# A change to a kernel

A Trainium2 kernel in Tile. Each change is traced through the code before it is run; then its result is given, and at the end why.

## The inputs

The reference program's inputs, by name, type and shape:

~~~text
x: float32 [6250, 128]
src: int32 [206250]
dst: int32 [206250]
edge_type_9: int32 [206250]
L0_gnn_W: float32 [128, 128]
L0_gnn_b: float32 [128]
L1_gnn_W_msg: float32 [128, 128]
L1_gnn_b_msg: float32 [128]
L1_gnn_edge_embed: float32 [9, 128]
L1_gnn_W_ih: float32 [384, 128]
L1_gnn_W_hh: float32 [384, 128]
L1_gnn_b_ih: float32 [384]
L1_gnn_b_hh: float32 [384]
~~~

## The kernel

This version passes the check below. Parts that the changes do not touch are left out, as marked.

~~~python
import itertools
from contextlib import ExitStack
import concourse.bass as bass
import concourse.tile as tile
from concourse import mybir
from concourse.bass import ds
from concourse.masks import make_identity
from concourse._compat import with_exitstack
F32 = mybir.dt.float32
BF16 = mybir.dt.bfloat16
F32R = mybir.dt.float32r
I32 = mybir.dt.int32
I16 = mybir.dt.int16
AF = mybir.ActivationFunctionType
ALU = mybir.AluOpType
AX = mybir.AxisListType
PSUM = bass.MemoryType.PSUM
DRAM = bass.MemoryType.DRAM
P = 128
N = 6250
NB = 49
NP = NB * P
H = 128
TYPES = 9
E = 206250
GT = 16
NG = 101
NT = NG * GT
CB = 7
NCH = NB // CB
EPS = 1e-5
HALF = P // 2
WP = 125
WB = 25
ROWS = 3
GB = 4
NW = NP // 2
TW = 32
SPAN = 32
CODES = NB + 1
DC = 2 * P
FRONT = [(0, P)] + [(d, DC) for d in range(P, NP, DC)]
HP = 7
SPL = 3
LEVELS = 4
BY_ACT = (0, 2, 4, 6)
NARROW = 1
BACK = [(0, 3 * P)] + [(d, min(4 * P, NP - d)) for d in range(3 * P, NP, 4 * P)]
def spread(n, k):
    return [n * (i + 1) // k for i in range(k)]
def general(tc, bad_i, x, src, dst, etype, w0T, b0, wmsgT, b_msg, emb, wihT, whhT, b_ih, b_hh, out):
# ... lines 52 to 55 left out
    with tc.If(bad), ExitStack() as ctx:
        dram = ctx.enter_context(tc.tile_pool(name="g_dram", bufs=1, space=DRAM))
        one = ctx.enter_context(tc.tile_pool(name="g_one", bufs=1))
        psp = ctx.enter_context(tc.tile_pool(name="g_ps", bufs=1, space=PSUM))
        xg = dram.tile([NP, H], F32, name="xg")
        hg = dram.tile([NP, H], F32, name="hg")
        table = dram.tile([NP, H], F32, name="table_g")
        outg = dram.tile([NP, H], F32, name="outg")
        counts = dram.tile([NP, TYPES], F32, name="counts_g")
        ident = one.tile([P, P], F32, name="g_ident")
        make_identity(nc, ident)
        ones = one.tile([P, P], F32, name="g_ones")
        nc.vector.memset(ones, 1.0)
        eps = one.tile([P, 1], F32, name="g_eps")
        nc.vector.memset(eps, EPS)
        iota = one.tile([P, P], F32, name="g_iota")
        nc.gpsimd.iota(iota, pattern=[[1, P]], base=0, channel_multiplier=0,
                       allow_small_or_imprecise_dtypes=True)
        starts = one.tile([P, NB], F32, name="g_starts")
        nc.gpsimd.iota(starts, pattern=[[P, NB]], base=0, channel_multiplier=0,
                       allow_small_or_imprecise_dtypes=True)
        w0 = one.tile([P, H], F32, name="g_w0")
        wmsg = one.tile([P, H], F32, name="g_wmsg")
        wih = one.tile([P, 3 * H], F32, name="g_wih")
        whh = one.tile([P, 3 * H], F32, name="g_whh")
        rows_b = one.tile([1, 5 * H], F32, name="g_rows_b")
        bhh_row = one.tile([1, 2 * H], F32, name="g_bhh_row")
        emb_sb = one.tile([TYPES, H], F32, name="g_emb")
        bmsg_sb = one.tile([TYPES, H], F32, name="g_bmsg")
        for to, of in (
            (w0, w0T),
            (wmsg, wmsgT),
            (wih, wihT),
            (whh, whhT),
            (rows_b[:, : 3 * H], b_ih.unsqueeze(0)),
# ... lines 91 to 99 left out
        zero = one.tile([P, H], F32, name="g_zero")
# ... lines 101 to 103 left out
        deg = one.tile([P, NB], F32, name="g_deg")
        nc.vector.memset(deg, 0.0)
        low_i = one.tile([P, GT], I32, name="g_low_i")
        idx = one.tile([P, GT], I32, name="g_idx")
        to_i = one.tile([P, GT], I32, name="g_to_i")
        typ_i = one.tile([P, GT], I32, name="g_typ_i")
        val = one.tile([P, GT], F32, name="g_val")
        hot = one.tile([P, GT, P], F32, name="g_hot")
        hot_n = one.tile([P, GT, NB], F32, name="g_hot_n")
        def one_hot(to, values, n):
            nc.vector.tensor_tensor(
                to,
                values.unsqueeze(2).to_broadcast([P, GT, n]),
                iota[:, :n].unsqueeze(1).to_broadcast([P, GT, n]),
                ALU.is_equal,
            )
        with tc.For_i(0, NG) as g:
# ... lines 121 to 127 left out
            ps = psp.tile([P, NB], F32, name="g_deg_ps")
# ... lines 129 to 131 left out
        norm = one.tile([P, NB], F32, name="g_norm")
        nc.vector.tensor_scalar(norm, deg, 1.0, None, op0=ALU.max)
        nc.scalar.activation(norm, norm, AF.Sqrt)
        nc.vector.reciprocal(norm, norm)
        xb = one.tile([P, H], F32, name="g_xb")
        f = one.tile([P, H], F32, name="g_f")
        st = one.tile([P, 6], F32, name="g_st")
        mv = one.tile([P, 2], F32, name="g_mv")
        rstd = one.tile([P, 1], F32, name="g_rstd")
        def layernorm():
            nc.vector.bn_stats(st, xb)
            nc.vector.bn_aggr(mv, st)
            nc.scalar.activation(rstd, mv[:, 1:2], AF.Sqrt, bias=eps)
            nc.vector.reciprocal(rstd, rstd)
            nc.vector.tensor_scalar(f, xb, mv[:, 0:1], 0.0, op0=ALU.subtract, op1=ALU.max)
            nc.vector.tensor_scalar(f, f, rstd, None, op0=ALU.mult)
# ... lines 148 to 152 left out
        rows = one.tile([P, GT, H], F32, name="g_rows")
        acc = one.tile([P, P], F32, name="g_acc")
        tacc = one.tile([P, TYPES], F32, name="g_tacc")
        hot_t = one.tile([P, GT, TYPES], F32, name="g_hot_t")
        def sums_to(w, of, types):
# ... lines 158 to 160 left out
            with tc.For_i(0, NG) as g:
# ... lines 162 to 172 left out
                ps = psp.tile([P, P], F32, name="g_acc_ps")
# ... lines 174 to 176 left out
                if types:
# ... lines 178 to 180 left out
                    pt = psp.tile([P, TYPES], F32, name="g_typ_ps")
# ... lines 182 to 184 left out
        with tc.For_i(0, NB) as w:
# ... lines 186 to 188 left out
            ps = psp.tile([P, H], F32, name="g_l0_ps")
# ... lines 190 to 196 left out
        cnt = one.tile([P, TYPES], F32, name="g_cnt")
        cntT = one.tile([TYPES, P], F32, name="g_cntT")
        hT = one.tile([P, P], F32, name="g_hT")
        msg = one.tile([P, P], F32, name="g_msg")
        rz = one.tile([P, 2 * H], F32, name="g_rz")
        n = one.tile([P, H], F32, name="g_n")
        with tc.For_i(0, NB) as w:
# ... lines 204 to 207 left out
            pt = psp.tile([P, P], F32, name="g_turn")
            nc.tensor.transpose(pt[:TYPES, :], cnt, ident)
            nc.vector.tensor_copy(cntT, pt[:TYPES, :])
            pm = psp.tile([P, P], F32, name="g_msg_ps")
# ... lines 212 to 214 left out
            ph = psp.tile([P, P], F32, name="g_turn")
            nc.tensor.transpose(ph, f, ident)
            nc.vector.tensor_copy(hT, ph)
            pg = psp.tile([P, 4 * H], F32, name="g_gates")
# ... lines 219 to 251 left out
):
# ... lines 253 to 255 left out
    const = ctx.enter_context(tc.tile_pool(name="const", bufs=1))
    early = ctx.enter_context(ExitStack())
    dram = ctx.enter_context(tc.tile_pool(name="dram", bufs=1, space=DRAM))
    flat = dram.tile([NT + 1, 2 * 4 * HALF], I16, name="flat")
    types_d = dram.tile([SPL * TYPES, NP], BF16, name="types_d")
    adj_d = [dram.tile([P, NB, n], BF16, name=f"adj_d{c}") for c, (_, n) in enumerate(BACK)]
    ident = const.tile([P, P], F32, name="ident")
    make_identity(nc, ident)
    ident_b = const.tile([P, P], BF16, name="ident_b")
    nc.vector.tensor_copy(ident_b, ident)
    ones = const.tile([P, P], F32, name="ones")
    nc.vector.memset(ones, 1.0)
    eps = const.tile([P, 1], F32, name="eps")
    nc.vector.memset(eps, EPS)
    iota = const.tile([P, P + 1], BF16, name="iota")
    nc.gpsimd.iota(iota, pattern=[[1, P + 1]], base=0, channel_multiplier=0,
                   allow_small_or_imprecise_dtypes=True)
    iota_1 = const.tile([P, P], BF16, name="iota_1")
    nc.vector.tensor_copy(iota_1, iota[:, 1:])
    xs = const.tile([P, NB, H], F32, name="xs")
    rstd = const.tile([P, NB], F32, name="rstd")
    sh = const.tile([P, NB], F32, name="sh")
    b0_b = const.tile([P, H], F32, name="b0_b")
    w0_sb = const.tile([P, H], F32, name="w0_sb")
    bih = const.tile([P, 3], F32, name="bih")
    bhh = const.tile([P, 3], F32, name="bhh")
    brz = const.tile([P, 2], F32, name="brz")
    emb_s = const.tile([SPL * TYPES, H], BF16, name="emb_s")
    reach = const.tile([P, NB], F32, name="reach")
    leave = const.tile([P, NB, len(BACK)], F32, name="leave")
    once = early.enter_context(tc.tile_pool(name="once", bufs=1))
    lo_t = once.tile([P, NW, 2], BF16, name="lo_t")
    code_t = once.tile([P, NW, 2], BF16, name="code_t")
    for t in (lo_t, code_t):
        nc.vector.memset(t[:, WP * WB :, :], 0.0)
    hot = [early.enter_context(tc.tile_pool(name="hot_a", bufs=1))]
    turns = itertools.count()
    def one_hot(to, twice, of):
        n, m = to.shape[1:]
        nc.vector.tensor_tensor(
            to.rearrange("p j (k t) -> p j k t", t=2),
            twice.unsqueeze(2).to_broadcast([P, n, m // 2, 2]),
            of[:, :m].rearrange("p (k t) -> p k t", t=2).unsqueeze(1).to_broadcast([P, n, m // 2, 2]),
            ALU.is_equal,
        )
    def hots(w0, place=None):
        if place is None:
            pool = hot[next(turns) % 2]
            hot_l = pool.tile([P, TW, P], BF16, name="hot_l")
            hot_c = pool.tile([P, TW, CODES], BF16, name="hot_c")
        else:
            hot_l = place[:, : TW * P].rearrange("p (t n) -> p t n", n=P)
            hot_c = place[:, TW * P : TW * (P + CODES)].rearrange("p (t n) -> p t n", n=CODES)
        one_hot(hot_l, lo_t[:, w0 : w0 + TW, :], iota)
        one_hot(hot_c, code_t[:, w0 : w0 + TW, :], iota_1)
        return hot_l, hot_c
    def run(steps, n):
        for _ in range(n):
            if next(steps, "end") == "end":
                return
    work = early.enter_context(tc.tile_pool(name="work", bufs=2, reuse_waits="tile"))
    adj_odd = early.enter_context(tc.tile_pool(name="adj_odd", bufs=1, reuse_waits="tile"))
    first_place = adj_odd.tile([P, NB, DC], BF16, name="adj").rearrange("p n d -> p (n d)")
    adj_first = first_place[:, : NB * P].rearrange("p (n d) -> p n d", d=P)
    with tc.tile_pool(name="pro", bufs=1) as pro, tc.manual_schedule(engines={mybir.EngineType.DVE}):
        look = ExitStack()
        raw = look.enter_context(tc.tile_pool(name="raw", bufs=1, side="right"))
        pps = look.enter_context(tc.tile_pool(name="turn_ps", bufs=6, space=PSUM))
        dps = look.enter_context(tc.tile_pool(name="row_ps", bufs=1, space=PSUM))
        heads = pro.tile([NG, GT], I32, name="heads")
        dst_i = raw.tile([P, NT], I32, name="dst_i")
        src_i = raw.tile([P, NT], I32, name="src_i")
        typ_i = raw.tile([P, NT], I32, name="typ_i")
        nc.sync.dma_start(out=heads, in_=dst[0, :].rearrange("(g t) -> g t", t=GT))
        nc.sync.dma_start(out=dst_i, in_=dst)
        nc.scalar.dma_start(out=src_i, in_=src)
        nc.sync.dma_start(out=typ_i, in_=etype)
        nc.vector.memset(xs[:, full, :], 0.0)
        for c in range(NCH):
            lo, hi = c * CB, min((c + 1) * CB, full)
            nc.sync.dma_start(
                out=xs[:, lo:hi, :], in_=x[lo * P : hi * P, :].rearrange("(b p) f -> p b f", p=P)
            )
        nc.sync.dma_start(out=xs[:tail, full, :], in_=x[full * P : N, :])
        emb_bmsg = work.tile([P, DC // P, H], F32, name="y", bufs=1)
        emb_f, bmsg_f = emb_bmsg[:TYPES, 0, :], emb_bmsg[:TYPES, 1, :]
        starts = raw.tile([NG, P], F32, name="starts")
        nc.gpsimd.iota(starts, pattern=[[2 * WB, P]], base=0, channel_multiplier=0,
                       allow_small_or_imprecise_dtypes=True)
        nodes = pro.tile([P, WB], F32, name="nodes")
        nc.gpsimd.iota(nodes, pattern=[[2, WB]], base=0, channel_multiplier=2 * WB,
                       allow_small_or_imprecise_dtypes=True)
        one_b = pro.tile([P, 1], BF16, name="one_b")
        nc.vector.memset(one_b, 1.0)
        less = raw.tile([NG, GT, P], BF16, name="less")
# ... lines 351 to 356 left out
        base_ps = dps.tile([P, 1], F32, name="base_ps")
        for j in range(GT):
            nc.tensor.matmul(base_ps, less[:, j, :], one_b[:NG, :], start=(j == 0), stop=(j == GT - 1))
        base = pro.tile([P, 1], F32, name="base")
        nc.vector.tensor_scalar(base, base_ps, 1.0, float(NT - SPAN + 1), op0=ALU.max, op1=ALU.min)
        nc.vector.tensor_scalar(base, base, -1.0, None, op0=ALU.add)
        base_i = pro.tile([P, 2], I32, name="base_i")
        for h in range(2):
            nc.vector.tensor_scalar(base_i[:, h : h + 1], base, float(h * HALF * NT), None, op0=ALU.add)
        span = pro.tile([P, 2, SPAN], I32, name="span")
        for h in range(2):
            nc.gpsimd.indirect_dma_start(
                out=span[:, h, :],
                out_offset=None,
                in_=dst.rearrange("p t -> (p t)").unsqueeze(1),
                in_offset=bass.IndirectOffsetOnAxis(ap=base_i[:, h : h + 1], axis=0),
            )
        nc.vector.tensor_scalar(base, base, 2.0, -1.0, op0=ALU.mult, op1=ALU.add)
        dst_f = raw.tile([P, NT], F32, name="dst_f")
        nc.scalar.copy(dst_f, dst_i)
        low_i = raw.tile([P, NT], I32, name="low_i")
        nc.vector.tensor_scalar(low_i, src_i, P - 1, None, op0=ALU.bitwise_and)
        low_b = raw.tile([P, NT], BF16, name="low_b")
        nc.scalar.copy(low_b, low_i)
        nc.vector.tensor_scalar(src_i, src_i, 7, None, op0=ALU.logical_shift_right)
        code_b = raw.tile([P, NT], BF16, name="code_b")
        nc.vector.tensor_copy(code_b, src_i)
        typ_b = raw.tile([P, NT], BF16, name="typ_b")
        nc.vector.tensor_scalar(typ_b, typ_i, 0.0, float(TYPES - 1), op0=ALU.max, op1=ALU.min)
        row_i = pro.tile([P, WB], I32, name="row_i")
        nc.vector.memset(row_i, 0.0)
        pick = raw.tile([WB, 2 * WP - WB], F32, name="pick")
        nc.gpsimd.memset(pick, 0.0)
        nc.gpsimd.tensor_copy(pick[:, WP - WB : WP], ident[:WB, :WB])
        is_less = raw.tile([P, WB, 2 * SPAN], BF16, name="is_less")
        row = pro.tile([P, WB], F32, name="row")
        def search():
            nc.vector.tensor_tensor(
                is_less,
                span.rearrange("p h t -> p (h t)").unsqueeze(1).to_broadcast([P, WB, 2 * SPAN]),
                nodes.unsqueeze(2).to_broadcast([P, WB, 2 * SPAN]),
                ALU.is_lt,
            )
        def search_sums():
            nc.vector.tensor_reduce(row, is_less, AX.X, ALU.add)
            nc.vector.tensor_scalar(row, row, base, 0.0, op0=ALU.add, op1=ALU.max)
            nc.vector.tensor_scalar(row, row, float(4 * HALF), None, op0=ALU.mult)
        st = pro.tile([P, NB, 6], F32, name="st")
        stats_left = iter(range(NB))
        def stats(n):
            for b in itertools.islice(stats_left, n):
                nc.vector.bn_stats(st[:, b, :], xs[:, b, :])
        def last_of_search():
            split = WP // WB
            row_ps = dps.tile([P, P], F32, name="row_ps")
            nc.tensor.transpose(row_ps[:WB, :], row, ident)
            row_t = raw.tile([WB, P], F32, name="row_t")
            nc.vector.tensor_copy(row_t, row_ps[:WB, :])
            stats(11)
            row2_ps = dps.tile([P, P], F32, name="row_ps")
            for r in range(split):
                nc.tensor.matmul(
                    row2_ps[:WP, :WB],
                    pick[:, WP - WB - r * WB : 2 * WP - WB - r * WB],
                    row_t[:, r:WP:split],
                    start=(r == 0),
                    stop=(r == split - 1),
                )
            nc.vector.tensor_copy(row_i[:WP, :], row2_ps[:WP, :WB])
        turned = raw.tile([P, NT // P + 1, 2, 4, HALF], I16, name="turned")
        for k0 in range(0, NT // P + 1, 4):
            k1 = min(k0 + 4, NT // P + 1)
            n = min(P, NT - k0 * P)
            for i, given in enumerate((dst_f, code_b, typ_b, low_b)):
                ps = pps.tile([P, 4, P], F32, name="turn")
                for k in range(k0, k1):
                    n = min(P, NT - k * P)
                    cols = slice(k * P, k * P + n)
                    nc.tensor.matmul(
                        ps[:n, k - k0, :],
                        given[:, cols],
                        ident if given is dst_f else ident_b,
                        start=True,
                        stop=True,
                    )
                to = turned[:n, k0:k1, :, i, :]
                halves = ps[:n, : k1 - k0, :].rearrange("p k (h j) -> p k h j", h=2)
                if i in (1, 2):
                    nc.vector.tensor_scalar(to, halves, 1.0, None, op0=ALU.add)
                else:
                    nc.scalar.copy(to, halves)
            if k0 == 0:
                stats(8)
            if k0 == 4:
                search()
            if k0 == 8:
                search_sums()
            if n == P:
                nc.sync.dma_start(
                    out=flat[k0 * P : k1 * P, :].rearrange("(k p) e -> p k e", p=P),
                    in_=turned[:, k0:k1].rearrange("p k h f e -> p k (h f e)"),
                )
            else:
                nc.sync.dma_start(out=flat[k0 * P : NT, :], in_=turned[:n, k0].rearrange("p h f e -> p (h f e)"))
        last_of_search()
        far = raw.tile([1, 4 * P], I16, name="far")
        nc.gpsimd.memset(far, -2.0)
        nc.sync.dma_start(out=flat[NT : NT + 1, :], in_=far)
        look.close()
        tab1_p = early.enter_context(tc.tile_pool(name="tab1_p", bufs=1, side="right"))
        tab1 = [
            tab1_p.tile([P, SPL, CB, H], BF16, name=f"tab1_{q}")
            if q < NARROW
            else tab1_p.tile([P, 2, CB, H], F32R, name=f"tab1_{q}")
            for q in range(NCH)
        ]
        look = ExitStack()
        wnd = look.enter_context(tc.tile_pool(name="wnd", bufs=2))
        pps = look.enter_context(tc.tile_pool(name="turn_ps", bufs=5, space=PSUM))
        tps = look.enter_context(tc.tile_pool(name="sums_ps", bufs=2, space=PSUM))
        dps = look.enter_context(tc.tile_pool(name="deg_ps", bufs=1, space=PSUM))
# ... lines 478 to 484 left out
        mine = [pro.tile([P, WB * ROWS, 2], I16, name=f"mine{d}") for d in range(2)]
        for d in range(2):
            nc.gpsimd.iota(mine[d].rearrange("p (b r) t -> p b r t", r=ROWS),
                           pattern=[[2 * WP, WB], [0, ROWS], [0, 2]], base=d, channel_multiplier=2,
                           allow_small_or_imprecise_dtypes=True)
        rows3 = SPL * TYPES
        both = 32 + rows3
        first_level = TYPES - LEVELS
        levels = pro.tile([P, LEVELS], F32, name="levels")
        nc.gpsimd.iota(levels, pattern=[[-2, LEVELS]], base=-2 * first_level - 1, channel_multiplier=0,
                       allow_small_or_imprecise_dtypes=True)
        nc.gpsimd.tensor_scalar(levels, levels, 0.5, None, op0=ALU.mult)
        sel = pro.tile([P, TYPES, both], BF16, name="sel")
        nc.gpsimd.memset(sel, 0.0)
        top = pro.tile([1, both], BF16, name="top")
        nc.gpsimd.memset(top, 0.0)
        for d in range(2):
            half = slice(d * HALF, (d + 1) * HALF)
            for k in range(TYPES):
                at = 32 * d + k
                last = at + 2 * TYPES + 1
                nc.gpsimd.memset(sel[half, k, at:last:TYPES], 1.0 if k < first_level else 0.5)
                if k > first_level:
                    nc.gpsimd.memset(sel[half, k, at - 1 : last - 1 : TYPES], -0.5)
            nc.gpsimd.memset(top[:, 32 * d + TYPES - 1 : 32 * d + rows3 : TYPES], float(HALF // 2))
        ones_b = pro.tile([TYPES, GB * WP], BF16, name="ones_b")
        nc.gpsimd.memset(ones_b, 1.0)
        counts_p = look.enter_context(tc.tile_pool(name="counts_p", bufs=1, side="right"))
        counts = counts_p.tile([rows3, NW, 2], BF16, name="counts")
        nc.gpsimd.memset(counts[:, WP * WB :, :], 0.0)
        stats(NB)
        mean = once.tile([P, NB], F32, name="mean")
        apart = pro.tile([P, NB], F32, name="apart")
        dev = once.tile([P, NB], F32, name="dev")
        nc.vector.tensor_sub(apart, st[:, :, 1], st[:, :, 4])
        nc.vector.tensor_add(dev, st[:, :, 2], st[:, :, 5])
        nc.vector.tensor_mul(apart, apart, apart)
        nc.vector.scalar_tensor_tensor(dev, apart, float(H // 4), dev, op0=ALU.mult, op1=ALU.add)
        nc.vector.tensor_scalar(dev, dev, 1.0 / H, EPS, op0=ALU.mult, op1=ALU.add)
        nc.vector.tensor_add(mean, st[:, :, 1], st[:, :, 4])
        nc.vector.tensor_add(brz, bih[:, :2], bhh[:, :2])
        nc.vector.tensor_add(emb_f, emb_f, bmsg_f)
        terms = pro.tile([TYPES, SPL, H], BF16, name="terms")
# ... lines 528 to 533 left out
        groups = [(b, min(GB, WB - b)) for b in range(0, WB, GB)]
        typ_of = {}
        def fetch(b0_, nb):
            got = wnd.tile([P, GB, ROWS, 4, HALF], I16, name="got")
            for b in range(nb):
                nc.gpsimd.indirect_dma_start(
                    out=got[:, b].rearrange("p r f j -> p (r f j)"),
                    out_offset=None,
                    in_=edges_flat,
                    in_offset=bass.IndirectOffsetOnAxis(ap=row_i[:, b0_ + b : b0_ + b + 1], axis=0),
                )
            typ_of[b0_] = wnd.tile([P, GB * WP], BF16, name="typ")
            w0_ = b0_ * WP
            turns_ = {i: pps.tile([P, 4, P], F32, name="turn") for i in (1, 0, 2)}
            n = nb * ROWS
            g = got[:, :nb].rearrange("p b r f j -> p (b r) f j")
            inside = wnd.tile([P, 2, GB * ROWS, HALF], BF16, name="inside", bufs=1)
            fields = wnd.tile([P, GB * ROWS, 3, 2, HALF], BF16, name="fields")
            for d in range(2):
                nc.vector.tensor_tensor(
                    inside[:, d, :n].rearrange("p a (j t) -> p a j t", t=2),
                    g[:, :, 0, :].rearrange("p a (j t) -> p a j t", t=2),
                    mine[d][:, b0_ * ROWS : b0_ * ROWS + n].unsqueeze(2).to_broadcast([P, n, HALF // 2, 2]),
                    ALU.is_equal,
                )
            for d in range(2):
                nc.vector.tensor_tensor(
                    fields[:, :n, :, d, :],
                    g[:, :, 1:, :],
                    inside[:, d, :n].unsqueeze(2).to_broadcast([P, n, 3, HALF]),
                    ALU.mult,
                )
            for i in (1, 0, 2):
                for b in range(nb):
                    for r in range(ROWS):
                        nc.tensor.matmul(
                            turns_[i][:, b, :],
                            fields[:, b * ROWS + r, i].rearrange("p d j -> p (d j)"),
                            ident_b,
                            start=(r == 0),
                            stop=(r == ROWS - 1),
                        )
            for i in (1, 0, 2):
                ws = turns_[i][:, :nb, :WP]
                if i == 1:
                    nc.scalar.copy(typ_of[b0_][:, : nb * WP].rearrange("j (b p) -> j b p", p=WP), ws)
                else:
                    to = (code_t, None, lo_t)[i][:, w0_ : w0_ + nb * WP, :]
                    nc.scalar.copy(
                        to.rearrange("j (b p) t -> j b p t", p=WP), ws.unsqueeze(3).to_broadcast([P, nb, WP, 2])
                    )
        def count(b0_, nb):
            n = nb * WP
            typ = typ_of.pop(b0_)[:, :n]
            sums_t = tps.tile([P, 512], F32, name="sums")
            for k in range(TYPES):
                if k < first_level:
                    m = wnd.tile([P, GB * WP], BF16, name="m_dve", bufs=6)
                    nc.vector.tensor_scalar(m[:, :n], typ, float(1 + k), None, op0=ALU.is_equal)
                else:
                    m = wnd.tile([P, GB * WP], BF16, name="m_act", bufs=4)
                    nc.scalar.activation(m[:, :n], typ, AF.Sign, bias=levels[:, k - first_level : k - first_level + 1])
                nc.tensor.matmul(sums_t[:both, :n], sel[:, k, :], m[:, :n], start=(k == 0), stop=False)
            nc.tensor.matmul(sums_t[:both, :n], top, ones_b[:1, :n], start=False, stop=True)
            for d in (0, 1):
                nc.scalar.copy(counts[:, b0_ * WP : b0_ * WP + n, d], sums_t[32 * d : 32 * d + rows3, :n])
        def degrees(c):
            blocks = slice(c * CB, (c + 1) * CB)
            deg = dps.tile([P, CB], F32, name="deg")
            for k in range(CB):
                w = (c * CB + k) * P // 2
                nc.tensor.matmul(
                    deg[:, k : k + 1],
                    counts[:TYPES, w : w + P // 2, :].rearrange("t w d -> t (w d)"),
                    ones_b[:, :1],
                    start=True,
                    stop=True,
                )
            nc.vector.scalar_tensor_tensor(
                scale[:, blocks], deg, 1.0, dev[:, blocks], op0=ALU.max, op1=ALU.mult
            )
            nc.vector.tensor_copy(reach[:, blocks], deg)
            nc.scalar.activation(scale[:, blocks], scale[:, blocks], AF.Sqrt)
        scale = once.tile([P, NB], F32, name="scale")
        shift_ = once.tile([P, NB], F32, name="shift_")
        f_of = {}
        def rows_of(c):
            blocks = slice(c * CB, (c + 1) * CB)
            nc.vector.reciprocal(scale[:, blocks], scale[:, blocks])
            nc.vector.scalar_tensor_tensor(
                shift_[:, blocks], mean[:, blocks], -0.5, scale[:, blocks], op0=ALU.mult, op1=ALU.mult
            )
            if c < NCH - 2:
                f_of[c] = wnd.tile([P, CB, H], F32, name="f1", bufs=1)
            else:
                place = wnd.tile([P, GB * ROWS, 3, 2, HALF], BF16, name="fields")
                place = place.rearrange("p a f d j -> p (a f d j)")[:, : 2 * CB * H]
                f_of[c] = place.bitcast(F32).rearrange("p (b f) -> p b f", f=H)
            for k in range(CB):
                b = c * CB + k
                to, of, by, add = f_of[c][:, k, :], xs[:, b, :], scale[:, b : b + 1], shift_[:, b : b + 1]
                if c >= NCH - 3:
                    nc.scalar.activation(to, of, AF.Identity, bias=add, scale=by)
                else:
                    nc.vector.tensor_scalar(to, of, by, add, op0=ALU.mult, op1=ALU.add)
        def terms_of(c):
            f, tab = f_of.pop(c), tab1[c]
            nc.vector.tensor_scalar(tab[:, 0], f, 0.0, None, op0=ALU.max)
            if c < NARROW:
                nc.vector.scalar_tensor_tensor(f, f, 0.0, tab[:, 0], op0=ALU.max, op1=ALU.subtract)
                nc.vector.tensor_copy(tab[:, 1], f)
                nc.vector.tensor_tensor(tab[:, 2], f, tab[:, 1], ALU.subtract)
            else:
                nc.vector.scalar_tensor_tensor(
                    tab[:, 1], f, 0.0, tab[:, 0].bitcast(F32), op0=ALU.max, op1=ALU.subtract
                )
        for i in range(NCH):
            if i >= 3:
                degrees(i - 3)
            fetch(*groups[i])
            if i >= 1:
                count(*groups[i - 1])
            if i >= 3:
                rows_of(i - 3)
                terms_of(i - 3)
        degrees(NCH - 3)
        count(*groups[NCH - 1])
        rows_of(NCH - 3)
        degrees(NCH - 2)
        early_hots = [hots(0)]
        rows_of(NCH - 2)
        degrees(NCH - 1)
        early_hots.append(hots(TW, first_place[:, NB * P :]))
        rows_of(NCH - 1)
        for c in (NCH - 3, NCH - 2, NCH - 1):
            terms_of(c)
        nc.sync.dma_start(out=types_d, in_=counts.rearrange("p w d -> p (w d)"))
        look.close()
    accp = ctx.enter_context(tc.tile_pool(name="acc_ps", bufs=2, space=PSUM, reuse_waits="tile"))
    def sums(nd, tables, pieces_of):
        acc = accp.tile([P, 512], F32, name="acc")
        twice = nd == P
        def steps():
            for q, tab in enumerate(tables):
                a = pieces_of(q)
                for i in range(HP):
                    for s in range(tab.shape[1]):
                        nc.tensor.matmul(
                            acc[:, : 2 * P].rearrange("f (t n) -> f t n", t=2) if twice else acc[:, :nd],
                            tab[:, s, i, :],
                            a[:, i, :P].unsqueeze(1).to_broadcast([P, 2, P]) if twice else a[:, i, :nd],
                            start=(q == 0 and i == 0 and s == 0),
                            stop=(q == len(tables) - 1 and i == HP - 1 and s == tab.shape[1] - 1),
                        )
                        yield
        return acc, steps()
    hot.append(early.enter_context(tc.tile_pool(name="hot_b", bufs=1)))
    with tc.tile_pool(name="adj_even", bufs=1, reuse_waits="tile") as adj_even, tc.tile_pool(
        name="wide1", bufs=3, reuse_waits="tile"
    ) as wide1p, tc.tile_pool(
        name="ev_ps", bufs=3, space=PSUM, reuse_waits="tile"
    ) as evp, tc.manual_schedule(
        engines={mybir.EngineType.PE, mybir.EngineType.Activation, mybir.EngineType.DVE}
    ):
        def build(adj, batch, parts):
            hot_l, hot_c = batch
            made = []
            for part in parts:
                ps = evp.tile([P, 2, 512], F32, name="ev")
                for j in range(8):
                    t = part * 8 + j
                    for d in range(2):
                        half = slice(d * HALF, (d + 1) * HALF)
                        nc.tensor.matmul(
                            ps[:, d, j * NB : (j + 1) * NB],
# ... lines 709 to 712 left out
                        )
                made.append((part, ps))
            for part, ps in made:
                nc.scalar.copy(
# ... lines 717 to 719 left out
        def first_layer(c, acc):
# ... lines 721 to 723 left out
            r = work.tile([P, DC], F32, name="rl", bufs=1)
# ... lines 725 to 731 left out
            y = work.tile([P, DC // P, H], F32, name="y", bufs=1)
# ... lines 733 to 735 left out
            st = work.tile([P, DC // P, 6], F32, name="st2")
            mv = work.tile([P, DC // P, 2], F32, name="mv2", bufs=3)
# ... lines 738 to 746 left out
        RUN = 32
        cast_at = {0: (1, 2), 2: (3,), 3: (4,), 4: (5,), 5: (6,)}
        TOTAL = (NARROW * SPL + (NCH - NARROW) * 2) * HP
        ROUNDS = DC // RUN
# ... lines 751 to 754 left out
        before, late = None, iter(())
        NC = len(FRONT)
        for c in range(NC + 1):
# ... lines 758 to 766 left out
            if c < NC:
                adjs[c] = (adj_even if c % 2 else adj_odd).tile([P, NB, DC], BF16, name="adj") if c > 0 else adj_first
            rounds = nd // RUN if c < NC else ROUNDS
            ends = spread(TOTAL, rounds)
            def cast(q):
                wide[q] = wide1p.tile([P, HP, DC], F32R, name="wide1")
                make = nc.scalar.copy if (q - NARROW) % 2 == 0 else nc.vector.tensor_copy
                make(wide[q][:, :, :n], done[:, q * HP : (q + 1) * HP, :n])
# ... lines 775 to 809 left out
    early_p = tc.tile_pool(name="tab2a", bufs=1, reuse_waits="tile")
    with early_p as tab2a, tc.tile_pool(name="gru_a", bufs=2, reuse_waits="tile") as gru_a, tc.tile_pool(
        name="tab2b", bufs=1, reuse_waits="tile"
    ) as tab2b, tc.tile_pool(name="f2_p", bufs=2, reuse_waits="tile") as f2p, tc.tile_pool(
        name="back", bufs=4, reuse_waits="tile"
    ) as backp, tc.tile_pool(name="gru", bufs=2, reuse_waits="tile") as gru, tc.tile_pool(name="wide", bufs=3, side="right", reuse_waits="tile") as wide, tc.tile_pool(
        name="gate_ps", bufs=1, space=PSUM
    ) as gps:
        ident_r = gru_a.tile([P, P], F32R, name="ident_r", bufs=1)
        wmsg_sb = gru_a.tile([P, H], F32, name="wmsg_sb", bufs=1)
        wih_sb = gru_a.tile([P, 3 * H], F32, name="wih_sb", bufs=1)
        whh_sb = gru_a.tile([P, 3 * H], F32, name="whh_sb", bufs=1)
        tab2 = [
            (tab2a if c < NCH - 2 else tab2b).tile([P, 2, CB, H], F32R, name=f"tab2_{c}") for c in range(NCH)
        ]
        for c in range(NCH):
            f = f2p.tile([P, CB, H], F32, name="f2")
# ... lines 827 to 835 left out
        def second_layer(d0, nd, acc):
            nb = nd // P
            b0_ = d0 // P
            types = gru_a.tile([SPL * TYPES, 512], BF16, name="types")
            nc.sync.dma_start(out=types[:, :nd], in_=types_d[:, d0 : d0 + nd])
            sum_sb = gru_a.tile([P, 512], F32, name="sum_sb")
            nc.scalar.copy(sum_sb[:, :nd], acc[:, :nd])
            hT_ps = gps.tile([P, 512], F32, name="tr")
# ... lines 844 to 852 left out
            hT = gru_a.tile([P, 512], F32, name="hT")
            nc.vector.tensor_copy(hT[:, :nd], hT_ps[:, :nd])
            yield
            msg_ps = gps.tile([P, 512], F32, name="msg_ps")
            nc.tensor.matmul(msg_ps[:, :nd], wmsg_sb, sum_sb[:, :nd], start=True, stop=False)
            nc.tensor.matmul(msg_ps[:, :nd], emb_s, types[:, :nd], start=False, stop=True)
            msg = gru.tile([P, 512], F32, name="msg")
            nc.scalar.copy(msg[:, :nd], msg_ps[:, :nd])
            yield
            gates = [gps.tile([P, 512], F32, name=f"gate{g}") for g in range(4)]
# ... lines 863 to 870 left out
            r = gru.tile([P, 512], F32, name="rg")
            z = gru.tile([P, 512], F32, name="zg")
            nc.scalar.activation(r[:, :nd], gates[0][:, :nd], AF.Sigmoid, bias=brz[:, 0:1])
            nc.scalar.activation(z[:, :nd], gates[1][:, :nd], AF.Sigmoid, bias=brz[:, 1:2])
            n = gru.tile([P, 512], F32, name="ng")
# ... lines 876 to 880 left out
            o = gru.tile([P, 512], F32, name="og")
# ... lines 882 to 885 left out
            o_ps = gps.tile([P, 512], F32, name="tr")
            for k in range(nb):
                nc.tensor.transpose(o_ps[:, k * P : (k + 1) * P], o[:, k * P : (k + 1) * P], ident)
            res = gru.tile([P, 4, H], F32, name="res")
# ... lines 890 to 900 left out
        def row_sums(q, c, piece):
            nc.vector.tensor_reduce(leave[:, q * HP : (q + 1) * HP, c], piece, AX.X, ALU.add)
        stages = 6
        before = None
        for c, (d0, nd) in enumerate(BACK):
            pieces = {}
            if 0 <= c - 2 < NB // HP:
                again = backp.tile([P, HP, 512], BF16, name="piece")
# ... lines 909 to 911 left out
            def block(q, c=c, nd=nd, pieces=pieces):
                if q not in pieces:
                    piece = backp.tile([P, HP, 512], BF16, name="piece")
                    nc.sync.dma_start(out=piece[:, :, :nd], in_=adj_d[c][:, q * HP : (q + 1) * HP, :])
                    pieces[q] = wide.tile([P, HP, 512], F32R, name="wide")
# ... lines 917 to 936 left out
        out_n = gru_a.tile([P, NB], F32, name="out_n", bufs=1)
        nc.vector.tensor_reduce(out_n, leave, AX.X, ALU.add)
        nc.vector.tensor_tensor(out_n, out_n, reach, ALU.not_equal)
        odd = gru_a.tile([P, 2], F32, name="odd", bufs=1)
# ... lines 941 to 943 left out
        odd_ps = gps.tile([P, 512], F32, name="msg_ps")
# ... lines 945 to 949 left out
def gnn_kernel(tc, *args):
    with tc.tile_pool(name="bad", bufs=1) as pool:
        bad_i = pool.tile([P, 1], I32, name="bad_i")
        by_matrix(tc, bad_i, *args)
        general(tc, bad_i, *args)
def kernel(**inputs):
# ... lines 956 to 959 left out
    def edges(name, fill):
        a = _np.asarray(inputs[name])
        a = _np.pad(a, (0, NT * P - E), constant_values=fill)
        return _np.ascontiguousarray(a.reshape(NT, P).T)
    def turned(name):
        return _np.ascontiguousarray(_np.asarray(inputs[name]).T)
    def same(name):
        return _np.ascontiguousarray(inputs[name])
    given = {
        "x": same("x"),
        "src": edges("src", N),
        "dst": edges("dst", N),
        "edge_type": edges("edge_type_9", 0),
        "L0_W_t": turned("L0_gnn_W"),
# ... lines 974 to 984 left out
    for name, a in given.items():
        arrays[f"in_{name}_dram"] = a
        args.append(nc.dram_tensor(f"in_{name}_dram", a.shape, mybir.dt.from_np(a.dtype), kind="ExternalInput").ap())
    args.append(nc.dram_tensor("out_0_dram", (N, H), F32, kind="ExternalOutput").ap())
# ... lines 989 to 993 left out
~~~

## The check

Each version is built for the chip and then run in the instruction-level simulator with its race detector on. The run must end, and the outputs must be finite and agree with the reference within bounds. A version can fail by a data race, a semaphore race, a deadlock, NaN or inf, wrong values, a read of memory that it has not written, or a refusal by the build. The simulator fills memory that was never written with NaN and refuses most reads of bytes that still belong to an earlier tile. Tile gives a tile its slot at its first write; tiles of one tag take their slots in the order in which the code first writes them, while other ready work may be reordered; a deadlock over slots is found when the kernel is built. The race detector takes semaphore waits and drains, with what follows from them, as order. Queue order serves between TensorE's matmuls and transposes, except in the row-tile case below; on another engine it does not order a compute instruction's write after an earlier compute instruction's read, whatever the distance. It also counts as data races, when nothing orders them, two engines on one PSUM bank and 32-partition quadrant, reads included; two matmuls from different row tiles of one tiling mode into one bank and quadrant; and two Pool instructions in which different Q7 cores both read or both write the same 16 partitions, the cores being counted from each operand's start partition. A wait on an engine's compute instruction covers its earlier compute instructions. Most reads of SBUF or PSUM bytes last written under another tensor's name are refused, padding included.

## Change 1, to the kernel above

~~~diff
--- before.py
+++ after.py
@@ -317,7 +317,9 @@
     adj_odd = early.enter_context(tc.tile_pool(name="adj_odd", bufs=1, reuse_waits="tile"))
     first_place = adj_odd.tile([P, NB, DC], BF16, name="adj").rearrange("p n d -> p (n d)")
     adj_first = first_place[:, : NB * P].rearrange("p (n d) -> p n d", d=P)
-    with tc.tile_pool(name="pro", bufs=1) as pro, tc.manual_schedule(engines={mybir.EngineType.DVE}):
+    with tc.tile_pool(name="pro", bufs=1) as pro, tc.manual_schedule(
+        engines={mybir.EngineType.PE, mybir.EngineType.Activation, mybir.EngineType.DVE}
+    ):
         look = ExitStack()
         raw = look.enter_context(tc.tile_pool(name="raw", bufs=1, side="right"))
         pps = look.enter_context(tc.tile_pool(name="turn_ps", bufs=6, space=PSUM))
@@ -357,6 +359,10 @@
         base_ps = dps.tile([P, 1], F32, name="base_ps")
         for j in range(GT):
             nc.tensor.matmul(base_ps, less[:, j, :], one_b[:NG, :], start=(j == 0), stop=(j == GT - 1))
+        dst_f = raw.tile([P, NT], F32, name="dst_f")
+        nc.scalar.copy(dst_f, dst_i)
+        low_i = raw.tile([P, NT], I32, name="low_i")
+        nc.vector.tensor_scalar(low_i, src_i, P - 1, None, op0=ALU.bitwise_and)
         base = pro.tile([P, 1], F32, name="base")
         nc.vector.tensor_scalar(base, base_ps, 1.0, float(NT - SPAN + 1), op0=ALU.max, op1=ALU.min)
         nc.vector.tensor_scalar(base, base, -1.0, None, op0=ALU.add)
@@ -372,15 +378,11 @@
                 in_offset=bass.IndirectOffsetOnAxis(ap=base_i[:, h : h + 1], axis=0),
             )
         nc.vector.tensor_scalar(base, base, 2.0, -1.0, op0=ALU.mult, op1=ALU.add)
-        dst_f = raw.tile([P, NT], F32, name="dst_f")
-        nc.scalar.copy(dst_f, dst_i)
-        low_i = raw.tile([P, NT], I32, name="low_i")
-        nc.vector.tensor_scalar(low_i, src_i, P - 1, None, op0=ALU.bitwise_and)
         low_b = raw.tile([P, NT], BF16, name="low_b")
         nc.scalar.copy(low_b, low_i)
         nc.vector.tensor_scalar(src_i, src_i, 7, None, op0=ALU.logical_shift_right)
         code_b = raw.tile([P, NT], BF16, name="code_b")
-        nc.vector.tensor_copy(code_b, src_i)
+        nc.scalar.copy(code_b, src_i)
         typ_b = raw.tile([P, NT], BF16, name="typ_b")
         nc.vector.tensor_scalar(typ_b, typ_i, 0.0, float(TYPES - 1), op0=ALU.max, op1=ALU.min)
         row_i = pro.tile([P, WB], I32, name="row_i")
@@ -427,7 +429,7 @@
         for k0 in range(0, NT // P + 1, 4):
             k1 = min(k0 + 4, NT // P + 1)
             n = min(P, NT - k0 * P)
-            for i, given in enumerate((dst_f, code_b, typ_b, low_b)):
+            for i, given in ((0, dst_f), (3, low_b), (2, typ_b), (1, code_b)):
                 ps = pps.tile([P, 4, P], F32, name="turn")
                 for k in range(k0, k1):
                     n = min(P, NT - k * P)
@@ -446,10 +448,9 @@
                 else:
                     nc.scalar.copy(to, halves)
             if k0 == 0:
-                stats(8)
+                search()
+                stats(4)
             if k0 == 4:
-                search()
-            if k0 == 8:
                 search_sums()
             if n == P:
                 nc.sync.dma_start(
@@ -531,24 +532,23 @@
                 nc.vector.tensor_sub(emb_f, emb_f, terms[:, s, :])
             nc.sync.dma_start(out=emb_s[s * TYPES : (s + 1) * TYPES, :], in_=terms[:, s, :])
         edges_flat = flat.rearrange("t e -> (t e)").unsqueeze(1)
-        groups = [(b, min(GB, WB - b)) for b in range(0, WB, GB)]
+        at = [0, *range(2, WB, GB), WB]
+        groups = [(b, to - b) for b, to in zip(at, at[1:])]
         typ_of = {}
+        got_of = {}
         def fetch(b0_, nb):
-            got = wnd.tile([P, GB, ROWS, 4, HALF], I16, name="got")
+            got_of[b0_] = wnd.tile([P, GB, ROWS, 4, HALF], I16, name="got")
             for b in range(nb):
                 nc.gpsimd.indirect_dma_start(
-                    out=got[:, b].rearrange("p r f j -> p (r f j)"),
+                    out=got_of[b0_][:, b].rearrange("p r f j -> p (r f j)"),
                     out_offset=None,
                     in_=edges_flat,
                     in_offset=bass.IndirectOffsetOnAxis(ap=row_i[:, b0_ + b : b0_ + b + 1], axis=0),
                 )
-            typ_of[b0_] = wnd.tile([P, GB * WP], BF16, name="typ")
-            w0_ = b0_ * WP
-            turns_ = {i: pps.tile([P, 4, P], F32, name="turn") for i in (1, 0, 2)}
+        def inside_of(b0_, nb):
             n = nb * ROWS
-            g = got[:, :nb].rearrange("p b r f j -> p (b r) f j")
+            g = got_of.pop(b0_)[:, :nb].rearrange("p b r f j -> p (b r) f j")
             inside = wnd.tile([P, 2, GB * ROWS, HALF], BF16, name="inside", bufs=1)
-            fields = wnd.tile([P, GB * ROWS, 3, 2, HALF], BF16, name="fields")
             for d in range(2):
                 nc.vector.tensor_tensor(
                     inside[:, d, :n].rearrange("p a (j t) -> p a j t", t=2),
@@ -556,6 +556,8 @@
                     mine[d][:, b0_ * ROWS : b0_ * ROWS + n].unsqueeze(2).to_broadcast([P, n, HALF // 2, 2]),
                     ALU.is_equal,
                 )
+            yield
+            fields = wnd.tile([P, GB * ROWS, 3, 2, HALF], BF16, name="fields")
             for d in range(2):
                 nc.vector.tensor_tensor(
                     fields[:, :n, :, d, :],
@@ -563,6 +565,7 @@
                     inside[:, d, :n].unsqueeze(2).to_broadcast([P, n, 3, HALF]),
                     ALU.mult,
                 )
+            turns_ = {i: pps.tile([P, 4, P], F32, name="turn") for i in (1, 0, 2)}
             for i in (1, 0, 2):
                 for b in range(nb):
                     for r in range(ROWS):
@@ -573,6 +576,9 @@
                             start=(r == 0),
                             stop=(r == ROWS - 1),
                         )
+            yield
+            w0_ = b0_ * WP
+            typ_of[b0_] = wnd.tile([P, GB * WP], BF16, name="typ")
             for i in (1, 0, 2):
                 ws = turns_[i][:, :nb, :WP]
                 if i == 1:
@@ -586,43 +592,55 @@
             n = nb * WP
             typ = typ_of.pop(b0_)[:, :n]
             sums_t = tps.tile([P, 512], F32, name="sums")
-            for k in range(TYPES):
-                if k < first_level:
-                    m = wnd.tile([P, GB * WP], BF16, name="m_dve", bufs=6)
-                    nc.vector.tensor_scalar(m[:, :n], typ, float(1 + k), None, op0=ALU.is_equal)
-                else:
-                    m = wnd.tile([P, GB * WP], BF16, name="m_act", bufs=4)
-                    nc.scalar.activation(m[:, :n], typ, AF.Sign, bias=levels[:, k - first_level : k - first_level + 1])
-                nc.tensor.matmul(sums_t[:both, :n], sel[:, k, :], m[:, :n], start=(k == 0), stop=False)
+            masks = []
+            for k in range(first_level, TYPES):
+                m = wnd.tile([P, GB * WP], BF16, name="m_act", bufs=4)
+                nc.scalar.activation(m[:, :n], typ, AF.Sign, bias=levels[:, k - first_level : k - first_level + 1])
+                masks.append((k, m))
+            yield
+            for k in range(first_level):
+                m = wnd.tile([P, GB * WP], BF16, name="m_dve", bufs=6)
+                nc.vector.tensor_scalar(m[:, :n], typ, float(1 + k), None, op0=ALU.is_equal)
+                masks.append((k, m))
+            yield
+            for i, (k, m) in enumerate(masks):
+                nc.tensor.matmul(sums_t[:both, :n], sel[:, k, :], m[:, :n], start=(i == 0), stop=False)
             nc.tensor.matmul(sums_t[:both, :n], top, ones_b[:1, :n], start=False, stop=True)
+            yield
             for d in (0, 1):
                 nc.scalar.copy(counts[:, b0_ * WP : b0_ * WP + n, d], sums_t[32 * d : 32 * d + rows3, :n])
+        deg_of = {}
         def degrees(c):
-            blocks = slice(c * CB, (c + 1) * CB)
-            deg = dps.tile([P, CB], F32, name="deg")
+            deg_of[c] = dps.tile([P, CB], F32, name="deg")
             for k in range(CB):
                 w = (c * CB + k) * P // 2
                 nc.tensor.matmul(
-                    deg[:, k : k + 1],
+                    deg_of[c][:, k : k + 1],
                     counts[:TYPES, w : w + P // 2, :].rearrange("t w d -> t (w d)"),
                     ones_b[:, :1],
                     start=True,
                     stop=True,
                 )
+        def scales(c):
+            blocks = slice(c * CB, (c + 1) * CB)
+            deg = deg_of.pop(c)
             nc.vector.scalar_tensor_tensor(
                 scale[:, blocks], deg, 1.0, dev[:, blocks], op0=ALU.max, op1=ALU.mult
             )
             nc.vector.tensor_copy(reach[:, blocks], deg)
+        def root(c):
+            blocks = slice(c * CB, (c + 1) * CB)
             nc.scalar.activation(scale[:, blocks], scale[:, blocks], AF.Sqrt)
-        scale = once.tile([P, NB], F32, name="scale")
-        shift_ = once.tile([P, NB], F32, name="shift_")
-        f_of = {}
-        def rows_of(c):
+        def shifts(c):
             blocks = slice(c * CB, (c + 1) * CB)
             nc.vector.reciprocal(scale[:, blocks], scale[:, blocks])
             nc.vector.scalar_tensor_tensor(
                 shift_[:, blocks], mean[:, blocks], -0.5, scale[:, blocks], op0=ALU.mult, op1=ALU.mult
             )
+        scale = once.tile([P, NB], F32, name="scale")
+        shift_ = once.tile([P, NB], F32, name="shift_")
+        f_of = {}
+        def rows_of(c, mine_, others):
             if c < NCH - 2:
                 f_of[c] = wnd.tile([P, CB, H], F32, name="f1", bufs=1)
             else:
@@ -632,9 +650,9 @@
             for k in range(CB):
                 b = c * CB + k
                 to, of, by, add = f_of[c][:, k, :], xs[:, b, :], scale[:, b : b + 1], shift_[:, b : b + 1]
-                if c >= NCH - 3:
+                if k in others:
                     nc.scalar.activation(to, of, AF.Identity, bias=add, scale=by)
-                else:
+                elif k in mine_:
                     nc.vector.tensor_scalar(to, of, by, add, op0=ALU.mult, op1=ALU.add)
         def terms_of(c):
             f, tab = f_of.pop(c), tab1[c]
@@ -647,24 +665,50 @@
                 nc.vector.scalar_tensor_tensor(
                     tab[:, 1], f, 0.0, tab[:, 0].bitcast(F32), op0=ALU.max, op1=ALU.subtract
                 )
-        for i in range(NCH):
-            if i >= 3:
-                degrees(i - 3)
-            fetch(*groups[i])
-            if i >= 1:
-                count(*groups[i - 1])
-            if i >= 3:
-                rows_of(i - 3)
-                terms_of(i - 3)
-        degrees(NCH - 3)
-        count(*groups[NCH - 1])
-        rows_of(NCH - 3)
+        ACT_ROWS = 3
+        fetch(*groups[0])
+        for i in range(len(groups)):
+            if i + 1 < len(groups):
+                fetch(*groups[i + 1])
+            new = inside_of(*groups[i])
+            old = count(*groups[i - 1]) if i >= 1 else iter(())
+            c = i - 3
+            run(old, 1)
+            run(new, 1)
+            if c >= 0:
+                shifts(c)
+            if 0 <= c + 1 < NCH:
+                degrees(c + 1)
+            run(new, 1)
+            if c >= 0:
+                rows_of(c, range(ACT_ROWS, CB), range(ACT_ROWS))
+            run(old, 1)
+            run(new, 1)
+            run(old, 2)
+            if c >= 0:
+                terms_of(c)
+            if 0 <= c + 1 < NCH:
+                scales(c + 1)
+                root(c + 1)
+        assert len(groups) == NCH
+        old = count(*groups[NCH - 1])
+        run(old, 1)
+        shifts(NCH - 3)
         degrees(NCH - 2)
+        run(old, 1)
+        scales(NCH - 2)
+        root(NCH - 2)
+        rows_of(NCH - 3, (), range(CB))
+        run(old, 2)
         early_hots = [hots(0)]
-        rows_of(NCH - 2)
         degrees(NCH - 1)
+        shifts(NCH - 2)
+        scales(NCH - 1)
+        root(NCH - 1)
+        rows_of(NCH - 2, (), range(CB))
         early_hots.append(hots(TW, first_place[:, NB * P :]))
-        rows_of(NCH - 1)
+        shifts(NCH - 1)
+        rows_of(NCH - 1, (), range(CB))
         for c in (NCH - 3, NCH - 2, NCH - 1):
             terms_of(c)
         nc.sync.dma_start(out=types_d, in_=counts.rearrange("p w d -> p (w d)"))
~~~

### Trace

**1. The diff, hunk by hunk.**
- `manual_schedule` of the `pro` block now covers PE and Activation as well as DVE.
- `dst_f` and `low_i` move above `base`; `code_b` is written by ScalarE instead of VectorE.
- The `turned` loop visits fields in the order 0, 3, 2, 1; `search()` moves to `k0 == 0`, `search_sums()` to `k0 == 4`; `stats(8)` becomes `stats(4)`.
- `groups` is rebuilt from `at`; `fetch` keeps only the gathers into `got` (bufs 2); `inside_of` is a three-part generator over `inside`, `fields`, `turn` (PSUM, bufs 5), `typ`.
- `count` is a four-part generator over `m_act` (4), `m_dve` (6), `sums` (PSUM, 2), `counts`.
- `degrees` splits into `degrees`, `scales`, `root`; `shifts` leaves `rows_of`; `deg` has bufs 1.
- The driving loop and tail are rewritten.

**2. Prologue moves.** `low_i` still reads `src_i` before `logical_shift_right` overwrites it, both on VectorE, and Tile tracks that dependency. `code_b` holds values 0..48 (6250 >> 7 = 48), exact in bf16; `nc.scalar.copy` from I32 SBUF is the form already used for `low_b`. The pairs `(0, dst_f), (1, code_b), (2, typ_b), (3, low_b)` are unchanged, so `turned` gets the same fields. `search()` reads `span` and `nodes`, both written above the loop. `search_sums()` follows it and precedes `last_of_search()`. `stats(NB)` drains the remaining blocks before `apart` reads `st`. Every producer precedes its consumer in the code.

**3. New groups.** `range(2, 25, 4)` gives 2, 6, 10, 14, 18, 22, so `at = [0, 2, 6, 10, 14, 18, 22, 25]`. Groups: (0,2), (2,4), (6,4), (10,4), (14,4), (18,4), (22,3). There are seven, so the assert holds, and each `nb` is at most `GB`. Group g writes `counts` columns `b0_ * WP` up to `(b0_ + nb) * WP`:
- g0: 0..250; g1: 250..750; g2: 750..1250; g3: 1250..1750
- g4: 1750..2250; g5: 2250..2750; g6: 2750..3125
- the memset covers 3125..3136 only.

The old groups ended at 500, 1000, and so on.

**4. What `degrees(c)` reads.** `w = (c * CB + k) * P // 2` with width 64, so chunk c reads columns 448c..448(c+1): ends 448, 896, 1344, 1792, 2240, 2688, 3136.

**5. When `count` writes.** `count` has three `yield`s. Call 1 emits the `m_act` masks, call 2 the `m_dve` masks, call 3 the matmuls, call 4 the copies into `counts`. In trip i the calls are `run(old, 1)`, `run(old, 1)`, `run(old, 2)`, so the copies for group i−1 come near the end of the trip. `degrees(c + 1)`, that is `degrees(i - 2)`, stands after the first call only. At that point in the code, groups 0..i−2 are written.

**6. Is every column written before `degrees` reads it?**
- i = 0: c + 1 = −2, no call. i = 1: c + 1 = −1, no call; the end of the trip writes g0, columns 0..250.
- i = 2: `degrees(0)` reads 0..448; written 0..250. With k = 3, `w = 192`, it reads 192..256, and 250..256 is unwritten. k = 4, 5, 6 read 256..448, all unwritten. The copy for g1 comes later in this trip.
- i = 3: `degrees(1)` needs 896; written to 750.
- i = 4: needs 1344; written to 1250.
- i = 5: needs 1792; written to 1750.
- i = 6: `degrees(4)` needs 2240; written to 2250. Covered.
- Tail: `degrees(NCH - 2)` needs 2688; written to 2750. `degrees(NCH - 1)` follows `run(old, 2)`, the third and fourth calls, so 3125 is written. Covered.

In the passing code `degrees(i - 3)` ran with groups 0..i−2 written: `degrees(0)` needed 448 against 1000. The change calls it one chunk earlier and shortens the first group. Tile takes dependencies in trace order, so the later copy is ordered after this read, not before it. Chunks 0 to 3 read unwritten columns on every schedule.

**7. What those bytes hold.** `counts_p` is opened with `side="right"` after `look.close()` released `raw`, which was also on the right side. `tab1_p` is allocated first on that side: 3·7·128·2 = 5376 bytes, plus 6·(2·7·128·4 = 7168) = 43008, together 48384 bytes. `raw` held `dst_i`, `src_i`, `typ_i`, `dst_f`, `low_i` at 1616·4 = 6464 each (32320), three bf16 tiles at 3232 (9696), `starts` 512, `less` 4096, `is_less` 3200, `turned` 13·1024 = 13312, `far` 1024, `pick` 900, `row_t` 512: 65572 bytes. `counts` takes 3136·2·2 = 12544 bytes, from 48384 to 60928, inside that range. `counts` already has a slot from the memset, so the read builds. The matmul operand `counts[:TYPES, 192:256, :]` then covers bytes most likely last written under a `raw` tile's name, which the check refuses. If they were never written, the read is still of unwritten memory.

**8. Does the build deadlock first, with three engines in code order?**
- `got` (2 slots): `fetch(i + 1)` needs the slot of `got` i−1, whose readers are all in trip i−1. In the code it is free by then.
- `turn` (5): three per trip, released by the copies at the third `run(new, 1)` of the same trip.
- `typ` (2): `typ` i is written while i−1 lives; i−2 finished a trip earlier.
- `m_act`: four masks in 4 slots, read by the matmuls in the same trip. `m_dve`: five in 6.
- `sums` (2): one per trip.
- `deg` (1): `scales(c + 1)` releases it in the trip that wrote it. In the tail, `scales(4)` ran in trip 6, and `scales(5)` precedes `degrees(6)`.
- `f1` (1): `terms_of(3)` ends trip 6 before `rows_of(4)`. Chunks 5 and 6 take the two `fields` slots, whose readers are in trips 5 and 6.

Every slot is released by instructions earlier in the code than its next writer, so no cycle forms. PSUM pools stay at 5 + 2 + 1 banks.

**9. Remaining places.** The first mask now has k = 5; `start=(i == 0)` sets the flag on it and it writes all `[:both, :n]`, so the sum is unchanged. `root(c)` of the previous trip precedes `shifts(c)`, which precedes `rows_of(c)`. `range(3, 7)` and `range(3)` cover all seven blocks, on disjoint SBUF columns of `f1`. `deg` is read by VectorE only and `sums` by ScalarE only; the `turn` copies of `inside_of` are ScalarE only. Lines 478–484 and 528–533 are left out, as are parts of `block`, `build`, `first_layer`, `kernel`, `second_layer` and `sums_to`; the finding does not rest on them.

**10. Forecast.** The build should succeed by step 8. The first fault is certain: `degrees(0)` in trip 2 reads `counts` columns 250..448 before `count(*groups[1])` writes them. The run is expected to stop there with a read of memory not yet written under that name. NaN in `deg` and `reach` would come only downstream, should that read be let through.

Verdict before the run: it reads memory that it has not written, or goes out of bounds (chance of passing: 3 in 100).

### Result

The version read memory that it had not written, or went out of bounds.

~~~text
RuntimeError: Attempt to read data for sbuf tensor counts_411 (id: 65) accessed memory that's potentially conflicting with
  - dst_i_137 (line 328, id: 28)
~~~

## Trying a fix

Step 6 found this: `counts_411` (id 65) is `counts`, read by `degrees(0)` before its copies. `dst_i_137` (line 328, id 28) is the `raw` tile of step 7. The repair must put `degrees(c + 1)` behind `run(old, 2)`, which keeps the short first group.

~~~diff
--- before.py
+++ after.py
@@ -678,6 +678,4 @@
             if c >= 0:
                 shifts(c)
-            if 0 <= c + 1 < NCH:
-                degrees(c + 1)
             run(new, 1)
             if c >= 0:
@@ -689,4 +687,5 @@
                 terms_of(c)
             if 0 <= c + 1 < NCH:
+                degrees(c + 1)
                 scales(c + 1)
                 root(c + 1)
~~~

At the new place, trips 2 to 6 have 750, 1250, 1750, 2250 and 2750 columns written, against 448, 896, 1344, 1792 and 2240 read. The tail already has 2750 for 2688 and the full width for 3136. The single `deg` slot is still released by the preceding `scales`, and no wait points backwards in the code. What remains is a fault that the early stop hid, in the reordered prologue or the left-out lines. Chance of passing: 85 in 100.

The patched version passed the check.

The run confirms that the read of unwritten columns is gone and that no hidden second fault stops this version; it was not run on a chip. The move cures the fault. In the code, `degrees(c + 1)` now follows the trip's `turn` and mask matmuls instead of preceding them. "The repair must put" is too strong: `range(GB, WB, GB)` in `at` would also cover each read, with 500 columns against 448.

## Why change 1 failed

The rule comes from the check: most reads of bytes last written under another tensor's name are refused. Before the change `degrees(i - 3)` ran with groups 0..i−2 written, in 500-column groups, which protected the read.

On a chip (not run) `deg`, `scale` and `reach` of chunks 0 to 3 would come in part from stale bytes. Whether the `ALU.not_equal` test of `out_n` against `reach` then sends the work to `general` lies in left-out lines.

The trace in hindsight. The forecast was right. Step 6 decided it, resting on the group ends of step 3 and the generator count of step 5; these hold. Step 7's sums recount correctly, but placing `counts` inside the old range of `raw` rested on a guess about the allocator's layout. The message settles that doubt: the bytes belonged to a `raw` tile, and the read was refused before any NaN arose. The failing version also got past the build, as step 8 expected. The trace did not weigh the fallback through `general`.

To carry over. When a producer becomes a generator advanced by `run`, when group bounds change, or when a consumer moves earlier, tabulate for each trip the last column written at that point of the code against the last column read.
